# A change to a kernel

A Trainium2 kernel in raw Bass. Each change is traced through the code before it is run; then its result is given, and at the end why.

## The inputs

From the reference program:

~~~python
kernel_name = 'mk_vit_tower_d1_tok_img768_r4_055f72'
~~~

The reference program's inputs, by name, type and shape:

~~~text
x: float32 [64, 12, 224, 224]
L0_tok_channel_weights: float32 [12, 192]
L0_attn_W_qkv: float32 [192, 576]
L0_attn_b_qkv: float32 [576]
L0_ffn_w_fc: float32 [768, 192]
L0_ffn_b_fc: float32 [768]
L0_ffn_w_proj: float32 [192, 768]
L0_ffn_b_proj: float32 [192]
L0_ffn_alpha_e: float32 [3]
L0_ffn_alpha_r: float32 [3]
~~~

## The kernel

This version passes the check below. Parts that the changes do not touch are left out, as marked.

~~~python
from contextlib import ExitStack
import numpy as np
import concourse.bass as bass
from concourse import mybir
F32 = mybir.dt.float32
F32R = mybir.dt.float32r
I32 = mybir.dt.int32
ALU = mybir.AluOpType
ACT = mybir.ActivationFunctionType
AX = mybir.AxisListType
IMAGES, CHANNELS, SIDE = 64, 12, 224
PATCH = 16
GRID = SIDE // PATCH
TOKENS = GRID * GRID
EMBED = 192
HIDDEN = 768
EPS = 1e-5
EMBED_CHOICES = (96, 144, 192)
RATIO_CHOICES = (2, 3, 4)
MIXES = len(EMBED_CHOICES) * len(RATIO_CHOICES)
GROUP = 4
GROUPS = IMAGES // GROUP
Q = 32
HALF = TOKENS // 2
PLANES = 16
TILES = GROUP * CHANNELS // PLANES
RUNS, RUN = 4, PATCH // 4
HALF_GRID = GRID // 2
PIECES = ((0, 2), (2, 4), (4, 6), (6, 7))
E2 = EMBED // 2
HT = HIDDEN // 128
PAIR_TOKENS = 2 * TOKENS
ONE_P = CHANNELS
CTX = CHANNELS
ONE_U = 2 * CHANNELS
BASIS = ONE_U + 1
ONE_F = BASIS
MAX_P = Q - 1
COLS = GROUP * CHANNELS
SEL_AT = 128
MASK_G = SEL_AT + TILES * 2 * COLS
MASK_S, ONE_B, LO_ACT, LO_W = MASK_G + 128, MASK_G + 256, MASK_G + 384, MASK_G + 385
QUADRANT = LO_W + 1
FULL = QUADRANT + GROUP
ROW_P, ROW_C, ROW_ONE_U, ROW_ONE_P, ROW_ONE_F, ROW_IN = 0, 128, 256, 384, 512, 640
ROW_OUT = ROW_IN + EMBED
ROW_48 = ROW_OUT + HIDDEN
ROWS = ROW_48 + COLS
PAIR_MASK = TILES * 2 * 128
PAIRED = PAIR_MASK + COLS
SLOTS = len(PIECES) * TILES
STEPS = 4 * SLOTS
LAG = 3
MAGIC = float(0x5F3759DF)
PE_ORDER = {
    "loop": {
        "sum_rows": (31, 47), "turn_phat": 61, "apply_a": 63, "scores": 65, "turn_max": 70, "scores_t": 72, "weigh": 75,
        "turn_context": 78, "turn_u": 81, "apply_g2": 86, "turn_uhat": 116,
        "hidden": (123, 124, 130, 132, 134, 137, 140, 141, 143, 145, 148, 148),
        "project": (139, 142, 147, 148, 148, 152, 153, 154, 154, 156, 157, 159, 161, 163, 165, 166, 168, 169, 173,
            175, 177, 180, 182, 185),
    },
    0: {
        "hidden": (122, 123, 130, 136, 139, 141, 143, 143, 143, 145, 148, 148),
    },
    13: {
        "project": (139, 142, 146, 147, 151, 157, 157, 157, 157, 157, 157, 159, 161, 163, 165, 166, 168, 169, 173,
            175, 178, 182, 183, 183),
    },
    14: {
        "project": (138, 141, 146, 147, 150, 151, 152, 153, 154, 155, 156, 158, 165, 165, 165, 166, 168, 168, 172,
            174, 178, 180, 183, 183),
    },
    15: {
        "hidden": (122, 123, 129, 131, 134, 136, 136, 140, 142, 145, 148, 152),
        "project": (138, 141, 143, 147, 150, 151, 152, 153, 154, 155, 156, 156, 157, 159, 161, 162, 164, 165, 169,
            171, 175, 177, 181, 181),
    },
}
ACT_ORDER = {
    "loop": {
        "copy_p_tok": 48, "copy_phat": 60, "copy_b": 61, "copy_max": 68, "exponentials": 69, "copy_context": 74,
        "copy_u": 79, "copy_uhat": 115, "gelu": (124, 124, 132, 133, 134, 141, 141, 141, 142, 146, 154, 156),
        "take_out": (147, 150, 155, 160, 167, 167, 182, 185),
    },
}
POOL_ORDER = {
    "loop": {
        "p_into_u": 65, "keep_u": (109, 143),
        "low_part": (123, 123, 123, 123, 124, 124, 124, 133, 136, 145, 157, 157),
    },
}
DVE_ORDER = {
    "loop": {
        "maxima": 17, "context": 19, "low_parts": 30,
    },
    0: {
        "low_parts": 31,
    },
    1: {
        "maxima": 18,
    },
}
PE_SETUP = {"basis": (0, 32), "gram": (1, 5), "f": (1, 23), "w1": (1, 38)}
ACT_SETUP = {"basis": (0, 41), "f": (1, 38), "w1": (1, 44)}
DVE_SETUP = {"centre": (0, 0), "gram": (0, 1), "scores": (0, 5), "biases": (0, 9), "basis": (1, 0),
             "g2": (1, 0), "f": (1, 8)}
def constants():
    full = np.zeros((128, FULL), np.float32)
    full[:, :128] = np.eye(128)
    plane, half = np.arange(128) // (2 * RUNS), np.arange(128) // RUNS % 2
    for t in range(TILES):
        for p in range(128):
            full[p, SEL_AT + COLS * (2 * t + half[p]) + PLANES * t + plane[p]] = 1.0
    block = np.kron(np.eye(GROUP), np.ones((Q, Q)))
    full[:, MASK_G:MASK_G + 128] = block / EMBED
    full[:, MASK_S:MASK_S + 128] = block / np.sqrt(EMBED)
    for b in range(GROUP):
        full[Q * b + ONE_P, ONE_B + Q * b + MAX_P] = 1.0
    quadrant = np.arange(128) // Q
    full[:, LO_ACT] = -(quadrant % 2)
    full[:, LO_W] = -(quadrant // 2)
    full[:, QUADRANT:] = np.kron(np.eye(GROUP), np.ones((Q, 1)))
    rows = np.zeros((CHANNELS, ROWS), np.float32)
    for b in range(GROUP):
        for c in range(CHANNELS):
            rows[c, ROW_P + Q * b + c] = 1.0
            rows[c, ROW_C + Q * b + CTX + c] = 1.0
            rows[c, ROW_48 + CHANNELS * b + c] = 1.0
        rows[0, ROW_ONE_U + Q * b + ONE_U] = 1.0
        rows[0, ROW_ONE_P + Q * b + ONE_P] = 1.0
        rows[0, ROW_ONE_F + Q * b + ONE_F] = 1.0
    for i, e in enumerate(EMBED_CHOICES):
        for j, r in enumerate(RATIO_CHOICES):
            k = len(RATIO_CHOICES) * i + j
            rows[k, ROW_IN:ROW_IN + e] = 1.0
            rows[k, ROW_OUT:ROW_OUT + r * e] = 1.0
    paired = np.zeros((COLS, PAIRED), np.float32)
    for t in range(TILES):
        for p in range(128):
            paired[PLANES * t + plane[p], 128 * (2 * t + half[p]) + p] = 1.0
    paired[:, PAIR_MASK:] = np.kron(np.eye(GROUP), np.ones((CHANNELS, CHANNELS))) / EMBED
    return full, rows, paired
def build(nc, x, cw, wqkv, bqkv, wfc, bfc, wproj, bproj, alpha_e, alpha_r, const_full, const_rows, const_paired, out):
    with ExitStack() as ctx:
        def sb(name, shape, dt=F32):
            return ctx.enter_context(nc.sbuf_tensor(name, shape, dt))
        def sem(name):
            return ctx.enter_context(nc.semaphore(name))
        cf = sb("cf", [128, FULL])
        cr = sb("cr", [CHANNELS, ROWS])
        cw_sb = sb("cw_sb", [CHANNELS, EMBED])
        cw_mean = sb("cw_mean", [CHANNELS, 1])
        cwc = sb("cwc", [CHANNELS, EMBED])
        wqkv_sb = sb("wqkv_sb", [E2, 2, 3 * EMBED])
        bqkv_sb = sb("bqkv_sb", [1, 3 * EMBED])
        bfc_sb = sb("bfc_sb", [1, HIDDEN])
        wproj_sb = sb("wproj_sb", [E2, 2, HIDDEN])
        bproj_sb = sb("bproj_sb", [1, EMBED])
        alpha_sb = sb("alpha_sb", [MIXES, 2])
        mix = sb("mix", [MIXES, 1])
        mix_in = sb("mix_in", [MIXES, EMBED])
        cwt_ctx = sb("cwt_ctx", [E2, 2, 128])
        cwt_48 = sb("cwt_48", [E2, 2, COLS])
        gram_48 = sb("gram_48", [COLS, COLS])
        qkt = sb("qkt", [E2, 4, 128])
        basis_mean = sb("basis_mean", [128, 1])
        basis_t = sb("basis_t", [E2, 2, 128])
        sel_gram = sb("sel_gram", [128, TILES, 2, 2, COLS])
        score_mat = sb("score_mat", [128, 128])
        g2 = sb("g2", [128, 128])
        resid = sb("resid", [128, GROUP, EMBED])
        f_stack = sb("f_stack", [128, HIDDEN], F32R)
        w1_hi = sb("w1_hi", [128, HT, EMBED], F32R)
        w1_lo = sb("w1_lo", [128, HT, EMBED], F32R)
        xs = sb("xs", [128, TILES, HALF_GRID, RUN * SIDE])
        pooled = sb("pooled", [128, TILES, HALF])
        p_tok = sb("p_tok", [HALF, 2, GROUP, CHANNELS])
        context_rows = sb("context_rows", [128, TOKENS])
        u_tok = sb("u_tok", [HALF, 2, GROUP, Q])
        phat_tok = sb("phat_tok", [HALF, 2, GROUP, Q])
        uhat_tok = sb("uhat_tok", [HALF, 2, GROUP, 4, Q])
        prod = sb("prod", [HALF, 2, 2, GROUP, BASIS])
        stat = sb("stat", [HALF, 4, 2, 2 * GROUP])
        newton = sb("newton", [HALF, 2, 2 * GROUP])
        phat_rows = sb("phat_rows", [128, TOKENS])
        b_rows = sb("b_rows", [128, TOKENS])
        probs_t = sb("probs_t", [HALF, GROUP, 2, TOKENS])
        three_halves = sb("three_halves", [HALF, 2, 2 * GROUP])
        zero = sb("zero", [128, 1])
        row_inv = sb("row_inv", [HALF, 2, GROUP])
        u_rows = sb("u_rows", [128, TOKENS])
        u_kept = [sb("u_kept0", [128, TOKENS]), sb("u_kept1", [128, TOKENS])]
        uhat_hi = sb("uhat_hi", [128, GROUP * TOKENS], F32R)
        uhat_stack = sb("uhat_stack", [128, GROUP * TOKENS], F32R)
        h_f32 = sb("h_f32", [128, 4, PAIR_TOKENS])
        h_hi = sb("h_hi", [128, 2, HT, PAIR_TOKENS], F32R)
        h_lo = sb("h_lo", [128, 2, HT, PAIR_TOKENS], F32R)
        out_sb = sb("out_sb", [128, 2, GROUP, EMBED])
        coef = probs_t[0:E2].rearrange("p b h k -> p (b h k)")[:, 0:2 * HIDDEN].rearrange("p (k h) -> p k h", k=2)
        w0t = h_f32[0:E2].rearrange("p s c -> p (s c)")[:, 0:2 * HIDDEN].rearrange("p (k h) -> p k h", k=2)
        cwt = prod[0:E2].rearrange("p n h b r -> p (n h b r)")[:, 0:256].rearrange("p (k c) -> p k c", k=2)
        wfc_sb = out_sb[:].rearrange("p h b e -> p (h b) e")[:, 0:HT, :]
        paired_sb = h_f32[0:COLS].rearrange("p s c -> p (s c)")[:, 0:PAIRED]
        w1_f32 = h_f32[:].rearrange("p s c -> p (s c)")[:, 0:HT * EMBED].rearrange("p (t e) -> p t e", t=HT)
        basis_sb, basis_c = out_sb[:, 1, 2, :], out_sb[:, 1, 3, :]
        f_hi = uhat_hi[:, 0:HIDDEN]
        ps = ctx.enter_context(nc.psum_tensor("ps", [128, 8, 512], F32))
        HB, OB = 4, 6
        x_landed = [sem(f"x_landed{slot}") for slot in range(SLOTS)]
        cf_landed = sem("cf_landed")
        cr_landed = sem("cr_landed")
        cw_landed = sem("cw_landed")
        wqkv_landed = sem("wqkv_landed")
        mix_landed = sem("mix_landed")
        wfc_landed = sem("wfc_landed")
        wproj_landed = sem("wproj_landed")
        setup_pe = sem("setup_pe")
        setup_act = sem("setup_act")
        setup_dve = sem("setup_dve")
        setup_pool = sem("setup_pool")
        setup_pool_self = sem("setup_pool_self")
        scored = sem("scored")
        reduced = sem("reduced")
        pool_summed = sem("pool_summed")
        p_tok_ready = sem("p_tok_ready")
        stat_steps = sem("stat_steps")
        newton_steps = sem("newton_steps")
        phat_tok_ready = sem("phat_tok_ready")
        phat_turned = sem("phat_turned")
        phat_rows_ready = sem("phat_rows_ready")
        b_summed = sem("b_summed")
        b_rows_ready = sem("b_rows_ready")
        scores_ready = sem("scores_ready")
        max_ready = sem("max_ready")
        max_turned = sem("max_turned")
        max_rows_ready = sem("max_rows_ready")
        scores_t_ready = sem("scores_t_ready")
        probs_t_ready = sem("probs_t_ready")
        context_summed = sem("context_summed")
        context_rows_ready = sem("context_rows_ready")
        context_ready = sem("context_ready")
        p_in_u_ready = sem("p_in_u_ready")
        row_inv_ready = sem("row_inv_ready")
        u_tok_ready = sem("u_tok_ready")
        u_turned = sem("u_turned")
        u_rows_ready = sem("u_rows_ready")
        g2_summed = sem("g2_summed")
        uhat_tok_ready = sem("uhat_tok_ready")
        uhat_turned = sem("uhat_turned")
        uhat_hi_ready = sem("uhat_hi_ready")
        uhat_ready = sem("uhat_ready")
        u_kept_ready = [sem("u_kept0_ready"), sem("u_kept1_ready")]
        hidden_summed = sem("hidden_summed")
        gelu_done = sem("gelu_done")
        h_lo_ready = sem("h_lo_ready")
        out_summed = sem("out_summed")
        out_ready = sem("out_ready")
        out_sent = [sem("out_sent0"), sem("out_sent1")]
        ident = cf[:, 0:128]
        x_tiles = x.rearrange("(n b) c (h i k r) w -> n (b c h) k i (r w)", b=GROUP, h=2, k=RUNS, r=RUN)
        out_tiles = out.rearrange("(n b) (h p) e -> n p b h e", b=2, h=2)
        PE_CWT, PE_G1, PE_ROWS, PE_QKT, PE_A, PE_COEF, PE_W0T, PE_BASIS, PE_BT, PE_G2, PE_F, PE_W1 = range(1, 13)
        ACT_CWT, ACT_SEL, ACT_QKT, ACT_COEF, ACT_W0T, ACT_BT, ACT_FHI, ACT_W1 = range(1, 9)
        DVE_CWC, DVE_MIX, DVE_GRAM, DVE_SCORE, DVE_BIAS, DVE_BASIS, DVE_CENTRED, DVE_G2, DVE_F = (
            3, 5, 6, 7, 8, 9, 12, 13, 14)
        POOL_W0T, POOL_WPROJ, POOL_W1 = range(1, 4)
        block = ctx.enter_context(nc.Block())
        def first(n):
            return is_step(n, 0)
        def order(table, m):
            return {**table["loop"], **table.get(m, {})} if isinstance(m, int) else table["loop"]
        def is_step(n, k):
            return isinstance(n, int) and n == k
        def run(engine, iteration, start=0):
            for n in range(start, GROUPS + LAG):
                if n == LAG:
                    with engine.Fori(LAG, GROUPS) as i:
                        iteration(i, set(range(LAG + 1)))
                elif n < LAG or n >= GROUPS:
                    iteration(n, {k for k in range(LAG + 1) if 0 <= n - k < GROUPS})
        @block.sync
        def _(sp):
            def load(n, slot):
                t, piece = divmod(slot, len(PIECES))
                for i in range(*PIECES[piece]):
                    sp.dma_start(xs[:, t, i, :],
                                 x_tiles[n, 2 * PLANES * t:2 * PLANES * (t + 1), :, i, :]).then_inc(x_landed[slot], 16)
            def reload(n, slot):
                sp.wait_ge(reduced, SLOTS * (n - 1) + slot + 1)
                load(n, slot)
            def send(m, half):
                sp.wait_ge(out_ready, 8 * m + 4 * half + 4)
                sp.dma_start(out_tiles[2 * m + half],
                             out_sb[0:HALF, half].rearrange("p (b h) e -> p b h e", b=2)).then_inc(out_sent[half], 16)
            def iteration(n, on, loads=True):
                for slot in range(SLOTS):
                    if loads:
                        reload(n + 1, slot)
                    if slot == 4 and 3 in on:
                        send(n - 3, 0)
                    if slot == 10 and 3 in on:
                        send(n - 3, 1)
            sp.dma_start(cr[:], const_rows).then_inc(cr_landed, 16)
            sp.dma_start(cw_sb[:], cw).then_inc(cw_landed, 16)
            sp.dma_start(cf[:], const_full).then_inc(cf_landed, 16)
            sp.dma_start(paired_sb, const_paired).then_inc(cf_landed, 16)
# ... lines 308 to 330 left out
        def _(dve):
            def reduce_piece(n, slot):
                t, piece = divmod(slot, len(PIECES))
                low, high = PIECES[piece]
                dve.wait_ge(x_landed[slot], 16 * (high - low) * n + 16 * (high - low))
                if piece == 0 and not first(n):
                    dve.wait_ge(pool_summed, 2 * n - 1 if t < 2 else 2 * n)
                rows = xs[:, t, low:high, :].rearrange("p i (r j k) -> p i j r k", r=RUN, k=PATCH)
                dve.tensor_reduce(pooled[:, t, GRID * low:GRID * high].rearrange("p (i j) -> p i j", j=GRID), rows,
                                  AX.XY, ALU.add).then_inc(reduced, 1)
            def statistics(n, norm1, norm2):
# ... lines 342 to 369 left out
                dve.tensor_scalar(stat[:, 2].bitcast(I32), stat[:, 1].bitcast(I32), -0.5, MAGIC,
                                  ALU.mult, ALU.add).then_inc(stat_steps, 1)
            def maxima(m):
                for b in range(GROUP):
                    dve.wait_ge(scores_ready, 4 * m + b + 1)
                    dve.tensor_reduce(phat_tok[:, :, b, MAX_P],
                                      ps[0:HALF, b, 0:PAIR_TOKENS].rearrange("p (h k) -> p h k", h=2),
                                      AX.X, ALU.max, negate=True).then_inc(max_ready, 1)
            def context(m):
                dve.wait_ge(context_ready, m + 1)
                sums = ps[0:HALF, 1, 256:512].rearrange("p (h b r) -> p h b r", h=2, b=GROUP)
                dve.reciprocal(row_inv[:], sums[:, :, :, ONE_P]).then_inc(row_inv_ready, 1)
                dve.wait_ge(row_inv_ready, m + 1)
                for h in range(2):
                    last = dve.tensor_tensor(u_tok[:, h, :, CTX:ONE_U], sums[:, h, :, 0:CHANNELS],
                                             row_inv[:, h, :].unsqueeze(2).broadcast_to([HALF, GROUP, CHANNELS]),
                                             ALU.mult)
                last.then_inc(u_tok_ready, 1)
            def low_parts(f):
                dve.wait_ge(uhat_hi_ready, f + 1)
                if not first(f):
                    dve.wait_ge(hidden_summed, 12 * f)
                for k in range(2):
                    last = dve.scalar_tensor_tensor(
                        out=uhat_stack[:, PAIR_TOKENS * k:PAIR_TOKENS * (k + 1)],
                        in0=uhat_hi[:, PAIR_TOKENS * k:PAIR_TOKENS * (k + 1)].bitcast(F32),
                        scalar=cf[:, LO_ACT:LO_ACT + 1], in1=ps[:, HB + k, 0:PAIR_TOKENS],
                        op0=ALU.mult, op1=ALU.add)
                last.then_inc(uhat_ready, 1)
# ... lines 399 to 411 left out
            def setup_gram():
                dve.wait_ge(cf_landed, 32)
                dve.tensor_copy(sel_gram[:, :, :, 0, :].rearrange("p t h c -> p (t h) c"),
                                cf[:, SEL_AT:MASK_G].rearrange("p (t c) -> p t c", c=COLS))
                dve.wait_ge(setup_pe, PE_G1)
                dve.tensor_tensor(gram_48[:], ps[0:COLS, 0, 0:COLS], paired_sb[:, PAIR_MASK:],
                                  ALU.mult).then_inc(setup_dve, 1)
            def setup_scores():
                dve.wait_ge(setup_pe, PE_A)
                dve.tensor_tensor(score_mat[:], ps[:, 1, 0:128], cf[:, MASK_S:MASK_S + 128],
                                  ALU.mult).then_inc(scored, 1)
                dve.wait_ge(scored, 1)
                dve.tensor_tensor(score_mat[:], score_mat[:], cf[:, ONE_B:ONE_B + 128], ALU.add).then_inc(setup_dve, 1)
            def setup_biases():
                dve.wait_ge(setup_pe, PE_W0T)
                dve.wait_ge(wfc_landed, 32)
                dve.wait_ge(wproj_landed, 32)
                for k in range(2):
                    dve.tensor_tensor(bfc_sb[0:1, 384 * k:384 * (k + 1)], bfc_sb[0:1, 384 * k:384 * (k + 1)],
                                      ps[0:1, 4 + k, 0:384], ALU.mult)
                dve.tensor_tensor(bproj_sb[:], bproj_sb[:], ps[0:1, 6, 0:EMBED], ALU.mult).then_inc(setup_dve, 1)
            def setup_basis():
                dve.wait_ge(setup_pe, PE_BASIS)
                for b in range(GROUP):
                    dve.tensor_scalar(resid[:, b], ps[:, 3, 256:256 + EMBED], cf[:, QUADRANT + b:QUADRANT + b + 1],
                                      None, ALU.mult)
                dve.tensor_copy(basis_sb, ps[:, 3, 0:EMBED]).then_inc(setup_dve, 1)
                dve.wait_ge(setup_dve, DVE_BASIS)
                dve.tensor_reduce(basis_mean[:], basis_sb, AX.X, ALU.add, negate=True).then_inc(setup_dve, 1)
                dve.wait_ge(setup_dve, 10)
                dve.tensor_scalar(basis_mean[:], basis_mean[:], 1.0 / EMBED, None, ALU.mult).then_inc(setup_dve, 1)
                dve.wait_ge(setup_dve, 11)
                dve.tensor_scalar(basis_c, basis_sb, basis_mean[:], None, ALU.add).then_inc(setup_dve, 1)
            def setup_g2():
                dve.wait_ge(setup_pe, PE_G2)
                dve.tensor_tensor(g2[:], ps[:, 1, 0:128], cf[:, MASK_G:MASK_G + 128], ALU.mult).then_inc(setup_dve, 1)
            def setup_f():
                dve.wait_ge(setup_act, ACT_FHI)
                for k in range(2):
                    last = dve.scalar_tensor_tensor(
                        out=f_stack[:, 384 * k:384 * (k + 1)], in0=f_hi[:, 384 * k:384 * (k + 1)].bitcast(F32),
                        scalar=cf[:, LO_W:LO_W + 1], in1=ps[:, 4 + k, 0:384], op0=ALU.mult, op1=ALU.add)
                last.then_inc(setup_dve, 1)
            SETUP = {"centre": setup_centre, "gram": setup_gram, "scores": setup_scores, "biases": setup_biases,
                     "basis": setup_basis, "g2": setup_g2, "f": setup_f}
            def iteration(n, on):
                for slot in range(SLOTS):
# ... lines 459 to 465 left out
                    for k in sorted(on, reverse=True):
                        m, now = n - k, SLOTS * k + slot
                        at = order(DVE_ORDER, m)
                        if now == at["maxima"]:
                            maxima(m)
                        if now == at["context"]:
                            context(m)
                        if now == at["low_parts"]:
                            low_parts(m)
            run(dve, iteration)
        @block.tensor
        def _(pe):
            def mm(o, a, b, start=True, stop=True):
                return pe.matmul(o, a, b, start=start, stop=stop)
# ... lines 480 to 528 left out
            def setup_basis():
                pe.wait_ge(setup_act, ACT_W0T)
                pe.wait_ge(setup_dve, DVE_BIAS)
                for at in (0, 256):
                    o = ps[:, 3, at:at + EMBED]
                    mm(o, cr[:, ROW_P:ROW_P + 128], cw_sb[:], True, False)
                    for k in range(2):
                        mm(o, cwt_ctx[:, k, :], wqkv_sb[:, k, 2 * EMBED:3 * EMBED], False, False)
                    last = mm(o, cr[0:1, ROW_ONE_U:ROW_ONE_U + 128], bqkv_sb[0:1, 2 * EMBED:3 * EMBED], False, at == 0)
                    if at:
                        last = mm(o, cr[0:1, ROW_ONE_U:ROW_ONE_U + 128], bproj_sb[0:1, :], False, True)
                last.then_inc(setup_pe, 1)
            def setup_gram():
                pe.wait_ge(setup_dve, DVE_CENTRED)
                for k in range(2):
                    last = pe.transpose(ps[0:E2, 2, 128 * k:128 * (k + 1)], basis_c[:, E2 * k:E2 * (k + 1)], ident)
                last.then_inc(setup_pe, 1)
                pe.wait_ge(setup_act, ACT_BT)
                for k in range(2):
                    last = mm(ps[:, 1, 0:128], basis_t[:, k, :], basis_t[:, k, :], k == 0, k == 1)
                last.then_inc(setup_pe, 1)
            def setup_f():
                pe.wait_ge(setup_pool, POOL_W0T)
                for j in range(2):
                    o = ps[:, 4 + j, 0:384]
                    for k in range(2):
                        mm(o, basis_t[:, k, :], w0t[:, k, 384 * j:384 * (j + 1)], k == 0, False)
                    last = mm(o, cr[0:1, ROW_ONE_F:ROW_ONE_F + 128], bfc_sb[0:1, 384 * j:384 * (j + 1)], False, True)
                last.then_inc(setup_pe, 1)
            def setup_w1():
                pe.wait_ge(setup_pool, POOL_WPROJ)
                pe.wait_ge(setup_dve, DVE_F)
                for t in range(HT):
                    for k in range(2):
                        at = EMBED * (t % 2) + E2 * k
                        last = pe.transpose(ps[:, (4, 6, 7)[t // 2], at:at + E2], wproj_sb[:, k, 128 * t:128 * (t + 1)],
                                            ident[0:E2, 0:E2])
                last.then_inc(setup_pe, 1)
            def sum_rows(n, part):
                o = ps[0:HALF, 0, 0:4 * COLS]
                for t in ((0, 1), (2,))[part]:
                    pe.wait_ge(reduced, SLOTS * n + len(PIECES) * (t + 1))
                    last = mm(o, pooled[:, t, :], sel_gram[:, t].rearrange("p h g c -> p (h g c)"), t == 0, t == 2)
                last.then_inc(pool_summed, 1)
            def turn_phat(m):
                pe.wait_ge(phat_tok_ready, 3 * m + 3)
                for h in range(2):
                    last = pe.transpose(ps[:, 0, HALF * h:HALF * (h + 1)],
                                        phat_tok[:, h].rearrange("p b r -> p (b r)"), ident[0:HALF, 0:HALF])
                last.then_inc(phat_turned, 1)
            def apply_a(m):
                pe.wait_ge(phat_rows_ready, m + 1)
                mm(ps[:, 0, 0:TOKENS], score_mat[:], phat_rows[:]).then_inc(b_summed, 1)
            def scores(m):
                pe.wait_ge(b_rows_ready, m + 1)
                if first(m):
                    pe.wait_ge(setup_dve, DVE_G2)
                for h in range(2):
                    for b in range(GROUP):
                        last = mm(ps[0:HALF, b, TOKENS * h:TOKENS * (h + 1)],
                                  phat_rows[Q * b:Q * (b + 1), HALF * h:HALF * (h + 1)], b_rows[Q * b:Q * (b + 1), :])
                        if h == 1:
                            last.then_inc(scores_ready, 1)
            def turn_max(m):
                pe.wait_ge(max_ready, 4 * m + 4)
                for h in range(2):
                    last = pe.transpose(ps[:, 0, HALF * h:HALF * (h + 1)],
                                        phat_tok[:, h].rearrange("p b r -> p (b r)"), ident[0:HALF, 0:HALF])
                last.then_inc(max_turned, 1)
            def scores_t(m):
                pe.wait_ge(max_rows_ready, m + 1)
                for b in range(GROUP):
                    for k in range(2):
                        last = mm(ps[0:HALF, b, TOKENS * k:TOKENS * (k + 1)],
                                  b_rows[Q * b:Q * (b + 1), HALF * k:HALF * (k + 1)], phat_rows[Q * b:Q * (b + 1), :])
                    last.then_inc(scores_t_ready, 1)
            def weigh(m):
                pe.wait_ge(probs_t_ready, 4 * m + 4)
                for k in range(2):
                    for b in range(GROUP):
                        last = mm(ps[Q * b:Q * (b + 1), 1, 0:TOKENS], phat_tok[:, k, b, :], probs_t[:, b, k, :],
                                  k == 0, k == 1)
                last.then_inc(context_summed, 1)
            def turn_context(m):
                pe.wait_ge(context_rows_ready, m + 1)
                for h in range(2):
                    last = pe.transpose(ps[0:HALF, 1, 256 + 128 * h:256 + 128 * (h + 1)],
                                        context_rows[:, HALF * h:HALF * (h + 1)], ident)
                last.then_inc(context_ready, 1)
            def turn_u(m):
                pe.wait_ge(u_tok_ready, m + 1)
                pe.wait_ge(p_in_u_ready, m + 1)
                for h in range(2):
                    last = pe.transpose(ps[:, 2, HALF * h:HALF * (h + 1)],
                                        u_tok[:, h].rearrange("p b r -> p (b r)"), ident[0:HALF, 0:HALF])
                last.then_inc(u_turned, 1)
            def apply_g2(m):
                pe.wait_ge(u_rows_ready, m + 1)
                for h in range(2):
                    last = mm(ps[0:HALF, 1, 128 * h:128 * (h + 1)], u_rows[:, HALF * h:HALF * (h + 1)], g2[:])
                last.then_inc(g2_summed, 1)
            def turn_uhat(m):
                pe.wait_ge(uhat_tok_ready, 2 * m + 2)
                if first(m):
# ... lines 633 to 642 left out
            def hidden(f, unit):
                if unit == 0:
                    pe.wait_ge(uhat_ready, f + 1)
                if not (first(f) and unit < 2):
                    pe.wait_ge(gelu_done, 12 * f + unit - 1)
                half, t = divmod(unit, HT)
                mm(ps[:, HB + unit % 2, 0:PAIR_TOKENS], f_stack[:, 128 * t:128 * (t + 1)],
                   uhat_stack[:, PAIR_TOKENS * half:PAIR_TOKENS * (half + 1)]).then_inc(hidden_summed, 1)
            def project(f, part):
                half = part // 12
                if first(f) and part == 0:
# ... lines 654 to 671 left out
            SETUP = {"basis": setup_basis, "gram": setup_gram, "f": setup_f, "w1": setup_w1}
            def iteration(n, on):
                for step in range(STEPS):
                    for k in sorted(on, reverse=True):
                        m, now = n - k, STEPS * k + step
                        at = order(PE_ORDER, m)
                        if now == at["sum_rows"][0]:
                            sum_rows(m, 0)
                        if now == at["sum_rows"][1]:
                            sum_rows(m, 1)
                        if now == at["turn_phat"]:
                            turn_phat(m)
                        if now == at["apply_a"]:
                            apply_a(m)
                        if now == at["scores"]:
                            scores(m)
                        if now == at["turn_max"]:
                            turn_max(m)
                        if now == at["scores_t"]:
                            scores_t(m)
                        if now == at["weigh"]:
                            weigh(m)
                        if now == at["turn_context"]:
                            turn_context(m)
                        if now == at["turn_u"]:
                            turn_u(m)
                        if now == at["apply_g2"]:
                            apply_g2(m)
                        if now == at["turn_uhat"]:
                            turn_uhat(m)
                        for unit in range(2 * HT):
                            if now == at["hidden"][unit]:
                                hidden(m, unit)
                        for part in range(24):
                            if now == at["project"][part]:
                                project(m, part)
                    for piece, build_piece in SETUP.items():
                        if is_step(n, PE_SETUP[piece][0]) and step == PE_SETUP[piece][1]:
# ... lines 710 to 713 left out
        def _(act):
# ... lines 715 to 731 left out
            def setup_basis():
                act.wait_ge(setup_pe, PE_BT)
                act.copy(basis_t[:], ps[0:E2, 2, 0:256].rearrange("p (k c) -> p k c", k=2)).then_inc(setup_act, 1)
            def setup_f():
                act.wait_ge(setup_pe, PE_F)
                act.copy(f_hi.rearrange("p (k c) -> p k c", k=2), ps[:, 4:6, 0:384]).then_inc(setup_act, 1)
            def setup_w1():
                act.wait_ge(setup_pe, PE_W1)
                act.copy(w1_f32[:, 0:2, :], ps[:, 4, 0:384].rearrange("p (t e) -> p t e", t=2))
                act.copy(w1_f32[:, 2:6, :].rearrange("p (a t) e -> p a (t e)", a=2), ps[:, 6:8, 0:384])
                act.copy(w1_hi[:, 0:2, :], ps[:, 4, 0:384].rearrange("p (t e) -> p t e", t=2))
                act.copy(w1_hi[:, 2:6, :].rearrange("p (a t) e -> p a (t e)", a=2),
                         ps[:, 6:8, 0:384]).then_inc(setup_act, 1)
            def copy_p_tok(m):
                act.wait_ge(pool_summed, 2 * m + 2)
                if not first(m):
                    act.wait_ge(p_in_u_ready, m)
                sums = ps[0:HALF, 0, 0:4 * COLS].rearrange("p (h g c) -> p h g c", h=2, g=2)
                act.copy(p_tok[:].rearrange("p h b r -> p h (b r)"), sums[:, :, 0, :]).then_inc(p_tok_ready, 1)
            def copy_phat(m):
                act.wait_ge(phat_turned, m + 1)
                act.copy(phat_rows[:], ps[:, 0, 0:TOKENS]).then_inc(phat_rows_ready, 1)
            def copy_b(m):
                act.wait_ge(b_summed, m + 1)
                act.copy(b_rows[:], ps[:, 0, 0:TOKENS]).then_inc(b_rows_ready, 1)
            def copy_max(m):
                act.wait_ge(max_turned, m + 1)
                act.copy(phat_rows[:], ps[:, 0, 0:TOKENS]).then_inc(max_rows_ready, 1)
            def exponentials(m):
                for b in range(GROUP):
                    act.wait_ge(scores_t_ready, 4 * m + b + 1)
                    act.activation(probs_t[:, b].rearrange("p k q -> p (k q)"), ps[0:HALF, b, 0:PAIR_TOKENS],
                                   ACT.Exp).then_inc(probs_t_ready, 1)
            def copy_context(m):
                act.wait_ge(context_summed, m + 1)
                act.copy(context_rows[:], ps[:, 1, 0:TOKENS]).then_inc(context_rows_ready, 1)
            def copy_u(m):
                act.wait_ge(u_turned, m + 1)
                if not first(m):
                    act.wait_ge(u_kept_ready[0], m)
                act.copy(u_rows[:], ps[:, 2, 0:TOKENS]).then_inc(u_rows_ready, 1)
            def copy_uhat(m):
                act.wait_ge(uhat_turned, m + 1)
                act.copy(uhat_hi[:].rearrange("p (k c) -> p k c", k=2),
                         ps[:, HB:HB + 2, 0:PAIR_TOKENS]).then_inc(uhat_hi_ready, 1)
            def gelu(f, unit):
                half, t = divmod(unit, HT)
                if not (first(f) and unit < 4):
                    act.wait_ge(h_lo_ready, 12 * f + unit - 3)
                if t == 0 and not first(f):
                    act.wait_ge(out_summed, 8 * f - 4 + 4 * half)
                act.wait_ge(hidden_summed, 12 * f + unit + 1)
                summed = ps[:, HB + unit % 2, 0:PAIR_TOKENS]
                act.activation(h_f32[:, unit % 4, :], summed, ACT.Gelu_apprx_tanh)
                act.activation(h_hi[:, half, t, :], summed, ACT.Gelu_apprx_tanh).then_inc(gelu_done, 1)
            def take_out(f, unit):
                half, tile = divmod(unit, 4)
                act.wait_ge(out_summed, 8 * f + 4 * half + tile + 1)
                if tile == 0 and not first(f):
                    act.wait_ge(out_sent[half], 16 * f)
                act.copy(out_sb[0:HALF, half, tile, :], ps[0:HALF, OB + tile % 2, 0:EMBED]).then_inc(out_ready, 1)
            SETUP = {"basis": setup_basis, "f": setup_f, "w1": setup_w1}
# ... lines 794 to 844 left out
            def setup_w1():
                pool.wait_ge(setup_act, ACT_W1)
                pool.tensor_tensor(w1_lo[:], w1_f32, w1_hi[:].bitcast(F32), ALU.subtract).then_inc(setup_pool, 1)
# ... lines 848 to 861 left out
            def scale_p(m):
                if not first(m):
                    pool.wait_ge(context_summed, m)
                for h in range(2):
                    pool.tensor_tensor(phat_tok[:, h, :, 0:CHANNELS], p_tok[:, h],
                                       inv_std[:, 0, h, :].unsqueeze(2).broadcast_to([HALF, GROUP, CHANNELS]),
                                       ALU.mult).then_inc(phat_tok_ready, 1)
                pool.memset(phat_tok[:, :, :, MAX_P:MAX_P + 1], 0.0).then_inc(phat_tok_ready, 1)
            def scale_u():
                shape = [HALF, GROUP, 4, BASIS]
                for h in range(2):
                    pool.tensor_tensor(uhat_tok[:, h, :, :, 0:BASIS],
                                       u_tok[:, h, :, 0:BASIS].unsqueeze(2).broadcast_to(shape),
                                       inv_std[:, 1, h, :].unsqueeze(2).unsqueeze(3).broadcast_to(shape),
                                       ALU.mult).then_inc(uhat_tok_ready, 1)
            def low_part(f, unit):
                half, t = divmod(unit, HT)
                pool.wait_ge(gelu_done, 12 * f + unit + 1)
                pool.tensor_tensor(h_lo[:, half, t, :], h_f32[:, unit % 4, :], h_hi[:, half, t, :].bitcast(F32),
                                   ALU.subtract).then_inc(h_lo_ready, 1)
            def p_columns(a):
                return a[:, :, :, 0:CHANNELS].rearrange("p h b r -> p (h b) r")
            zeros = zero[0:HALF, :].unsqueeze(2).broadcast_to([HALF, 2 * GROUP, CHANNELS])
            def p_into_u(m):
                if not first(m):
                    pool.wait_ge(uhat_tok_ready, 2 * m)
                pool.tensor_tensor(p_columns(u_tok), p_tok[:].rearrange("p h b r -> p (h b) r"), zeros,
                                   ALU.add).then_inc(p_in_u_ready, 1)
            def keep_u(f, half):
                if half == 0:
                    pool.wait_ge(u_rows_ready, f + 1)
                else:
                    pool.wait_ge(u_kept_ready[0], f + 1)
                if not first(f):
                    pool.wait_ge(out_summed, 8 * f - 4 + 4 * half)
                    if half == 0:
                        pool.wait_ge(u_kept_ready[1], f)
                pool.tensor_tensor(u_kept[half][:], (u_rows, u_kept[0])[half][:],
                                   zero[:].broadcast_to([128, TOKENS]), ALU.add).then_inc(u_kept_ready[half], 1)
# ... lines 901 to 924 left out
def kernel(x, L0_tok_channel_weights, L0_attn_W_qkv, L0_attn_b_qkv, L0_ffn_w_fc, L0_ffn_b_fc, L0_ffn_w_proj,
# ... lines 926 to 929 left out
    arrays = {
# ... lines 931 to 934 left out
        "alpha_r": np.tile(L0_ffn_alpha_r, len(EMBED_CHOICES)).reshape(-1, 1),
# ... lines 936 to 939 left out
    args = [nc.dram_tensor(k, v.shape, F32, kind="ExternalInput").ap() for k, v in arrays.items()]
    out = nc.dram_tensor("out", (IMAGES, TOKENS, EMBED), F32, kind="ExternalOutput").ap()
# ... lines 942 to 945 left out
~~~

## The check

Each version is built for the chip and then run in the instruction-level simulator with its race detector on. The run must end, and the outputs must be finite and agree with the reference within bounds. A version can fail by a data race, a semaphore race, a deadlock, NaN or inf, wrong values, a read of memory that it has not written, or a refusal by the build. The simulator fills memory that was never written with NaN and refuses most reads of bytes that still belong to an earlier tile.

## Change 1, to the kernel above

~~~diff
--- before.py
+++ after.py
@@ -54,11 +54,11 @@
 MAGIC = float(0x5F3759DF)
 PE_ORDER = {
     "loop": {
-        "sum_rows": (31, 47), "turn_phat": 61, "apply_a": 63, "scores": 65, "turn_max": 70, "scores_t": 72, "weigh": 75,
-        "turn_context": 78, "turn_u": 81, "apply_g2": 86, "turn_uhat": 116,
+        "sum_rows": (31, 47), "turn_phat": 61, "apply_a": 63, "scores": 65, "turn_max": 72, "scores_t": 73, "weigh": 77,
+        "turn_context": 79, "turn_u": 82, "apply_g2": 87, "turn_uhat": 116,
         "hidden": (123, 124, 130, 132, 134, 137, 140, 141, 143, 145, 148, 148),
-        "project": (139, 142, 147, 148, 148, 152, 153, 154, 154, 156, 157, 159, 161, 163, 165, 166, 168, 169, 173,
-            175, 177, 180, 182, 185),
+        "project": (139, 142, 147, 148, 148, 152, 153, 154, 154, 156, 157, 159, 161, 163, 165, 166, 168, 169, 170,
+            171, 172, 179, 181, 185),
     },
     0: {
         "hidden": (122, 123, 130, 136, 139, 141, 143, 143, 143, 145, 148, 148),
@@ -92,7 +92,7 @@
 }
 DVE_ORDER = {
     "loop": {
-        "maxima": 17, "context": 19, "low_parts": 30,
+        "maxima": 17, "context": 20, "low_parts": 30,
     },
     0: {
         "low_parts": 31,
~~~

### Trace

1. Hunks in order.
 - PE_ORDER loop: `turn_max` 70→72, `scores_t` 72→73, `weigh` 75→77, `turn_context` 78→79, `turn_u` 81→82, `apply_g2` 86→87. These touch banks 0-3, `phat_rows`, `probs_t`, `context_rows`, `u_tok` and their semaphores.
 - PE_ORDER loop `project`, parts 18-23: 173,175,177,180,182,185 → 170,171,172,179,181,185. Banks 6 and 7, `out_summed`.
 - DVE_ORDER loop `context`: 19→20. Bank 1 columns 256:512, `row_inv`, `u_tok`, `u_tok_ready`.

2. Units: SLOTS = 4·3 = 12 and STEPS = 48. PE events for k=1 now fall at steps 24, 25, 29, 31, 34 and 39. Parts 18-23 fall at k=3 steps 26, 27, 28, 35, 37 and 41. DVE `context` moves from k=1 slot 7 to slot 8.

3. Does the later `turn_max` block ACT? `copy_max` is 68, ACT step 20, and waits `max_turned`. PE reaches step 24 after parts 12-16 (steps 17, 19, 21, 22, 24). Reuse of banks 6 and 7 for tiles 4 and 5 would need `take_out` units 2 and 3, at ACT steps 11 and 16, both before step 20. No cycle appears; `project`'s own waits are partly left out.

4. Do the early parts 18-20 collide with `take_out`? Units 4 and 5 are both 167, ACT step 23, behind `exponentials` (step 21), which needs `scores_t` at PE step 25. Part 17 is also step 25, and k=3 precedes k=1. Both come before part 18 at step 26, so a wait on unit 4 can be met. Whether `project` carries that wait is in the omitted lines.

5. Is bank 0 safe at step 31, where `turn_context` (k=1) and `sum_rows` part 0 (k=0) now share a step? `weigh` at step 29 already passed `pe.wait_ge(probs_t_ready, 4 * m + 4)`, so ACT has finished reading bank 0. `turn_context` is emitted first, and `sum_rows` needs reduced slots 0-7, which DVE issues before `context`. This closes.

6. Bank 1: `apply_g2` at step 39 follows `turn_u`, whose `pe.wait_ge(u_tok_ready, m + 1)` comes after the DVE reads. `hidden` unit 2 (130, step 34) waits for gelu 0 at ACT step 28, ahead of `copy_u` at 31. This closes too.

7. What else sits on DVE slot 8? `DVE_SETUP` has `"f": (1, 8)`, so in iteration n=1 `setup_f` shares the slot with `context(0)`. Which is emitted first? The dispatch is in the omitted part of `iteration`, but that gap lies between `for slot in range(SLOTS):` and `for k in sorted(on, reverse=True):`. The printed k loop ends directly in `run(dve, iteration)`. The setup dispatch therefore precedes the k loop: `setup_f`, then `context(0)`. Formerly `context(0)`, at slot 7, came before `setup_f`.

8. Can `setup_f` finish before `context(0)`? It starts with `dve.wait_ge(setup_act, ACT_FHI)`, value 7. `ACT_SETUP` puts ACT's `"f"` at (1, 38), step 38 of n=1, since ACT's numbers, like PE's, run over 48 steps (`"basis": (0, 41)`). For m=0 in n=1 ACT first has `copy_u` at 79-48 = step 31, with `act.wait_ge(u_turned, m + 1)`, that is `u_turned` ≥ 1.

9. `u_turned` comes from PE `turn_u(0)` at 82-48 = step 34, after `pe.wait_ge(u_tok_ready, m + 1)`, that is ≥ 1. The only printed increment of `u_tok_ready` is the last line of DVE `context(0)`, now queued behind `setup_f`. The cycle is DVE `setup_f` → ACT `setup_f` behind `copy_u(0)` → PE `turn_u(0)` → DVE `context(0)` → DVE `setup_f`. Each sequencer holds at its wait, and no other printed increment reaches these thresholds.

10. Could ACT pass `setup_f` before `copy_u(0)`? ACT's `iteration` is left out, but 31 precedes 38 under the shared numbering. The old placement agrees: with `context` at slot 7 the chain ran through to ACT step 38, then DVE slot 8. Does an override save m=0? `DVE_ORDER[0]` changes only `low_parts`, so `context` stays 20.

11. Later trips have no setup piece at slot 8 and look harmless, but n=1 is never completed. The stall holds on every schedule and precedes any possible bank conflict in `project`, and no wrong output is produced first. The forecast is a deadlock in iteration 1, with DVE waiting on `setup_act` ≥ 7, ACT on `u_turned` ≥ 1 and PE on `u_tok_ready` ≥ 1.

Verdict before the run: it deadlocks (chance of passing: 4 in 100).

### Result

The version deadlocked.

~~~text
DeadlockException: Deadlock detected!
simulate(): machine quiescent with 31 timeline(s) still parked — deadlock:
  core 0 I-144: parked on SemWait { wait: SyncWait { sync_type: semaphore, id: 125, ant_name: Some("reduced"), wait_mode: sem_ge_imm, wait_value: Some(22), wait_reg: None }, receive_overhead_ns: 0 }
  core 0 I-1975: parked on SemWait { wait: SyncWait { sync_type: semaphore, id: 147, ant_name: Some("u_turned"), wait_mode: sem_ge_imm, wait_value: Some(1), wait_reg: None }, receive_overhead_ns: 8 }
  core 0 I-2461: parked on SemWait { wait: SyncWait { sync_type: semaphore, id: 120, ant_name: Some("setup_act"), wait_mode: sem_ge_imm, wait_value: Some(8), wait_reg: None }, receive_overhead_ns: 35 }
[cut]
~~~

## Trying a fix

Step 9 found it: `u_turned` ≥ 1 is ACT's `copy_u(0)`; `setup_act` ≥ 8 is Pool's `setup_w1`; `reduced` ≥ 22 is SP after slot 8's piece. DVE's line is cut. `setup_f` must follow `context(0)`; moving it alone keeps the new `context` slot everywhere.

~~~diff
--- before.py
+++ after.py
@@ -105,5 +105,5 @@
 ACT_SETUP = {"basis": (0, 41), "f": (1, 38), "w1": (1, 44)}
 DVE_SETUP = {"centre": (0, 0), "gram": (0, 1), "scores": (0, 5), "biases": (0, 9), "basis": (1, 0),
-             "g2": (1, 0), "f": (1, 8)}
+             "g2": (1, 0), "f": (1, 9)}
 def constants():
     full = np.zeros((128, FULL), np.float32)
~~~

At slot 9, `setup_f` follows `context(0)`, so `turn_u(0)`, `copy_u(0)` and ACT's `setup_f` can run. PE's `setup_w1` at step 38 then gets `DVE_F`; `apply_g2(0)` at step 39 now follows it, but nothing printed needs that product first. No semaphore total or memory changes. The remaining risks are the left-out waits in `project` and `statistics`, and a fault in the advanced parts 18 to 20 that this deadlock hid. Chance of passing: 88 in 100.

The patched version passed the check.

The pass confirms that slot 9 for DVE's `setup_f` breaks the cycle, and that no second fault lay behind it in the simulator; it was not run on a chip. The patch cures the fault and keeps every slot of the change; only `setup_f` moves, one slot later than in the passing kernel. An entry `"context": 19` in `DVE_ORDER[0]` is another place to mend it, not run.

## Why change 1 failed

A wait on another engine, here a setup piece's, must not sit ahead of work on its own queue that the awaited increment needs, directly or through further engines. The rule comes from each engine's in-order waits. The passing kernel had `context` at 19, slot 7, one slot before `setup_f`. By the code's waits a chip would hang too (not run): no engine in the cycle can reach the increment another waits for.

The trace in hindsight. The forecast was right. Step 7 decided it, by noticing that `setup_f` and `context(0)` now share slot 8 and inferring their order from where the omitted lines lie; steps 8 and 9 closed the cycle. Step 10 rested on ACT's left-out `iteration`; the park on `u_turned` ≥ 1 confirms that ACT stopped at `copy_u(0)`. SP's wait for `reduced` ≥ 22 fits a DVE that stopped at 12 + 9 = 21, in slot 8. Step 4 left `project`'s omitted waits open. The patched version passed with the same early parts 18-20, so in the simulator they neither race nor block.

To carry over. When a step moves in a per-engine slot table, check it against the waits that it now comes after on its queue, one-time setup entries included. Then follow each such wait through the other engines to see whether it depends on the moved step.
